# A change to a kernel

A Trainium2 kernel in raw Bass. Each change is traced through the code before it is run; then its result is given, and at the end why.

## The inputs

From the reference program:

~~~python
kernel_name = 'mk_prb_d1_jaxref_r8_92d24f'
~~~

The reference program's inputs, by name, type and shape:

~~~text
L0_attn_x: float32 [2, 1024, 128]
L0_attn_in_proj_w: float32 [4, 384, 128]
L0_attn_in_proj_b: float32 [4, 384]
L0_attn_out_proj_w: float32 [4, 128, 128]
L0_attn_out_proj_b: float32 [4, 128]
L0_attn_ffn1_w: float32 [4, 512, 128]
L0_attn_ffn1_b: float32 [4, 512]
L0_attn_ffn2_w: float32 [4, 128, 512]
L0_attn_ffn2_b: float32 [4, 128]
L0_attn_ln1_w: float32 [4, 128]
L0_attn_ln1_b: float32 [4, 128]
L0_attn_ln2_w: float32 [4, 128]
L0_attn_ln2_b: float32 [4, 128]
L0_attn_final_w: float32 [128]
L0_attn_final_b: float32 [128]
L0_ffn_router_w: float32 [128, 8]
L0_ffn_router_b: float32 [8]
L0_ffn_w1: float32 [8, 128, 512]
L0_ffn_b1: float32 [8, 512]
L0_ffn_w2: float32 [8, 512, 128]
L0_ffn_b2: float32 [8, 128]
~~~

## The kernel

This version passes the check below. Parts that the changes do not touch are left out, as marked.

~~~python
from contextlib import ExitStack
import concourse.bass as bass
from concourse import mybir
F32 = mybir.dt.float32
BF16 = mybir.dt.bfloat16
U32 = mybir.dt.uint32
ALU = mybir.AluOpType
ACT = mybir.ActivationFunctionType
AXX = mybir.AxisListType.X
ds = bass.ds
B, T, D, L, H, F, E = 2, 1024, 128, 4, 16, 512, 8
P = 128
HD = D // H
NT = B * T // P
TB = T // P
G = 4
UN = B * H // G
FT = F // P
ROWS = 64
# ... lines 20 to 24 left out
P1_GROUPS = []
for _i in range(TB):
# ... lines 27 to 50 stand in the diff
        def sem(name):
            return ctx.enter_context(nc.semaphore(name))
        def dram(name, shape, dt=F32):
            return nc.dram_tensor(name, shape, dt, kind="Internal").ap()
        PS = ctx.enter_context(nc.psum_tensor("PS", [P, 8, 512], F32))
        kst = dram("kst", [B, H, ROWS, T], BF16)
        qst = dram("qst", [B, H, ROWS, T], BF16)
        onum = dram("onum", [UN, G * HD, T])
        oden = dram("oden", [UN * G, T])
        orec = dram("orec", [UN * G, T])
# ... lines 61 to 68 stand in the diff
        b2e = sb("b2e", [E, D])
        finw = sb("finw", [P, 2, D])
        wA = sb("wA", [P, 3 * D + 4])
        wV = sb("wV", [P, D])
        wR = sb("wR", [P, 2, D])
        wB = sb("wB", [P, D + 2])
        NW = 2 * F + FT
        wE = [sb(f"wE{i}", [P, NW]) for i in range(3)]
        xin = sb("xin", [P, NT, D])
        xr = sb("xr", [P, NT, D])
        acc = sb("acc", [P, NT, D])
        xc = sb("xc", [P, NT, D])
        xn0T = sb("xn0T", [P, B, T])
        xnT = sb("xnT", [P, B, T])
# ... lines 83 to 98 left out
        OT = x32[:, :, 0, :]
        rT = x32[:, :, 1, :]
# ... lines 101 to 103 left out
        Kop = sb("Kop", [P, 2, 2, T], BF16)
        Qop = sb("Qop", [P, 2, 2, T], BF16)
        mx = sb("mx", [P, 2, TB, G, 2])
# ... lines 107 to 110 left out
        PR = sb("PR", [P, 4, 2, 512])
        osb = sb("osb", [P, 2, 512])
# ... lines 113 to 125 stand in the diff
        c_m = [sem(f"c_m{i}") for i in range(2)]
# ... lines 127 to 135 stand in the diff
        xv = x.rearrange("b (t p) d -> p (b t) d", p=P)
# ... lines 137 to 145 stand in the diff
        @block.sync
# ... lines 147 to 154 stand in the diff
                sp.dma_start(dst, src).then_inc(S["c_const"], 16)
            for b in range(B):
                for dst, src in ((kst, kcov), (qst, qcov)):
                    sp.dma_start(dst[b, :, 6 * HD:ROWS, :].rearrange("h r t -> h (r t)"), src)\
                        .then_inc(S["c_con"], 16)
# ... lines 160 to 167 left out
            def minus_max(U, par):
                sp.wait_ge(S["s_mrow"], U + 1 + CR_M)
                for h in range(G):
                    sp.dma_start(Qop[64 * (h % 2) + MROW:64 * (h % 2) + MROW + 3, par, h // 2, :],
                                 mrow[3 * h:3 * h + 3, par, :]).then_inc(c_m[par], 16)
            def outputs(u, U, qh):
                sp.wait_ge(S["s_oev"], 2 * U + qh + 1 + CR_OEV)
                cols = slice(512 * qh, 512 * qh + 512)
                for h in range(G):
                    sp.dma_start(onum[ds(u, 1), HD * h:HD * h + HD, cols].rearrange("u r t -> (u r) t"),
                                 osb[32 * h:32 * h + HD, qh, :]).then_inc(c_o[qh], 16)
                sp.dma_start(oden[ds(G * u, G), cols], osb[HD:P:32, qh, :]).then_inc(c_o[qh], 16)
            def stage(l, u, par, more):
                U = 8 * l + u
                minus_max(U, par)
                outputs(u, U, 0)
                if more:
                    sp.wait_ge(S["s_s2"], 24 * U + 16)
                    load(u + 2, U, par, 0)
# ... lines 187 to 192 stand in the diff
                for e in range(2):
                    sp.dma_start(wE[e][:, :], moe[ds(2 * l + e, 1), :, :].rearrange("l p n -> (l p) n"))\
                        .then_inc(S["c_wA"], 16)
                for b in range(B):
# ... lines 197 to 204 left out
                    if b == 0:
# ... lines 206 to 208 left out
                        sp.dma_start(wB[:, :], cB[ds(l, 1), :, NW:]
                                     .rearrange("l p n -> (l p) n")).then_inc(S["c_wB"], 16)
                        sp.dma_start(wE[2][:, :], cB[ds(l, 1), :, 0:NW]
                                     .rearrange("l p n -> (l p) n")).then_inc(S["c_wB"], 16)
                        sp.dma_start(wR[:, :, :], rA[ds(l, 1), 1:3, :].to_broadcast([P, 2, D]))\
                            .then_inc(S["c_wB"], 16)
# ... lines 215 to 240 stand in the diff
            sp.wait_ge(S["c_out"], 32)
        @block.gpsimd
        def _(pool):
# ... lines 244 to 250 left out
            def split(l, b, s):
                n = 4 * l + 2 * b + s
                pool.wait_ge(S["s_hi"], n + 1)
                pool.tensor_tensor(x32[:, b, s, :], x32[:, b, s, :], parts[:, 0, b, s, :], ALU.subtract)\
                    .then_inc(S["s_r"], 1)
# ... lines 256 to 263 stand in the diff
                                 vsb[:, ds(u, 1), :, :].rearrange("p u k (g e) -> p (u k) g e", g=G))\
                    .then_inc(S["s_vb"], 1)
            def max_parts(U, par):
                wait_apart(pool, S["s_negm"], U + 1)
                pool.tensor_copy(mp[:, par, :, :, 0], negm[:, par, :, :]).then_inc(S["s_mpool"], 1)
                pool.wait_ge(S["s_mpool"], 4 * U + 1)
                pool.tensor_tensor(mres[:, par, :, :], negm[:, par, :, :], mp[:, par, :, :, 0], ALU.subtract)\
                    .then_inc(S["s_mpool"], 1)
                wait_apart(pool, S["s_mpool"], 4 * U + 2)
                pool.tensor_copy(mp[:, par, :, :, 1], mres[:, par, :, :]).then_inc(S["s_mpool"], 1)
# ... lines 274 to 284 stand in the diff
                for h in range(2):
# ... lines 286 to 290 left out
                values(0, 0)
# ... lines 292 to 306 stand in the diff
        def _(act):
            act.sem_inc(S["s_exp"], CR_EXP)
# ... lines 309 to 317 stand in the diff
                    act.activation(dst[:, h, :], src, ACT.Identity, scale=w[0], bias=w[1]).then_inc(S["s_lnev"], 1)
            def gelu(l, c):
                m = CH * l + c
                for f in range(FT):
                    act.wait_ge(S["s_h"], 4 * m + f + 1)
# ... lines 323 to 329 stand in the diff
            def exps(U, t):
                n = P2_JOBS[t][3]
                for a in range(2):
                    c = 2 * t + a
                    act.wait_ge(S["s_s2"], 24 * U + c + 1)
                    if a == 0:
                        act.wait_ge(S["s_pv"], 12 * U + t - 1 + CR_PV)
                    act.activation(PR[:, 2 * (t % 2) + a, :, 0:n], PS[:, 2 * (c % 2):2 * (c % 2) + 2, 0:n], ACT.Exp)\
                        .then_inc(S["s_exp"], 1)
            def sums_out(U, qh):
# ... lines 340 to 355 stand in the diff
            act.activation(gT[:, :], PS[0:E, 4:8, :], ACT.Copy).then_inc(S["s_gT"], 1)
# ... lines 357 to 363 stand in the diff
                        act.wait_ge(S["s_q32"], n + 1)
# ... lines 365 to 402 stand in the diff
                    for f in range(FT):
# ... lines 404 to 462 stand in the diff
                if t == 0:
# ... lines 464 to 479 stand in the diff
                                pe.wait_ge(c_m[par], 64 * (nth + 1))
# ... lines 481 to 500 stand in the diff
                                 start=True, stop=True)
# ... lines 502 to 510 left out
            last.then_inc(S["s_a0p"], 1)
# ... lines 512 to 518 stand in the diff
                    for s in range(2):
# ... lines 520 to 525 left out
                    for t in range(TB):
                        last = pe.matmul(PS[:, 4 + 2 * b + t // 4, P * (t % 4):P * (t % 4) + P],
                                         xnT[:, b, P * t:P * t + P], wA[:, 2 * D:3 * D], start=True, stop=True)
                    last.then_inc(S["s_v"], 1)
# ... lines 530 to 574 stand in the diff
                for t in range(TB):
                    last = dve.bn_stats(st[:, h, t, :], src[:, TB * h + t, :])
                last.then_inc(S["s_lnst"], 1)
                wait_apart(dve, S["s_lnst"], idx + 1)
                for t in range(TB):
                    last = dve.bn_aggr(mv[:, h, t, :], st[:, h, t, :])
                last.then_inc(S["s_lnag"], 1)
                dve.wait_ge(S["s_lnag"], idx + 1)
                dve.tensor_scalar(ve[:, h, :], mv[:, h, :, 1], EPS, None, ALU.add).then_inc(S["s_lnve"], 1)
            def ln_apply(idx, h, src, dst):
                dve.wait_ge(S["s_lnrs"], idx + 1)
                for t in range(TB):
                    last = dve.tensor_scalar(dst[:, TB * h + t, :], src[:, TB * h + t, :], mv[:, h, t, 0:1],
                                             rstd[:, h, t:t + 1], ALU.subtract, ALU.mult)
                last.then_inc(S["s_lnxc"], 1)
# ... lines 590 to 615 stand in the diff
                    .then_inc(S["s_negm"], 1)
            for h in range(2):
# ... lines 618 to 624 stand in the diff
            dve.wait_ge(S["s_lg"], 1)
            for t in range(NT):
# ... lines 627 to 656 left out
            dve.wait_ge(S["s_ms"], 3)
# ... lines 658 to 664 stand in the diff
                for b in range(B):
# ... lines 666 to 672 left out
                    for a in range(2):
                        last = dve.tensor_tensor(
                            vsb[:, 4 * b:4 * b + 4, 4 * a:4 * a + 4, :].rearrange("p g k e -> p k g e"),
                            PS[:, 4 + 2 * b + a, :].rearrange("p (k g e) -> p k g e", k=4, g=4),
                            wV[:, :].rearrange("p (o g e) -> p o g e", o=1, g=4).to_broadcast([P, 4, 4, G * HD]),
                            ALU.add)
# ... lines 679 to 722 stand in the diff
                dve.wait_ge(S["s_lnxc"], 4 * L + 3 + h)
                o = xc[:, TB * h:TB * h + TB, :]
# ... lines 725 to 728 left out
                    dve.tensor_tensor(o, o, other, op).then_inc(S["s_fin"], 1)
                    dve.wait_ge(S["s_fin"], 4 * h + k + 1)
def bf16_bits(a):
    import numpy as np
    w = np.ascontiguousarray(a, np.float32).view(np.uint32).astype(np.uint64)
    return ((w + 0x7FFF + ((w >> 16) & 1)) >> 16).astype(np.uint16)
# ... lines 735 to 738 left out
    for _ in range(n):
# ... lines 740 to 742 left out
    return out
# ... lines 744 to 757 stand in the diff
    for h in range(H):
        pos = slopes[h].astype(np.float64) * np.arange(T)
# ... lines 760 to 764 left out
        kcon[h, 3:6] = one
# ... lines 766 to 772 stand in the diff
    import concourse.bacc as _bacc
# ... lines 774 to 783 left out
    layout = dict(
        x=a["a_x"],
        cA=cat([a["a_in_proj_w"].transpose(0, 2, 1), col(a["a_ln1_w"]), col(a["a_ln1_b"]),
                col(bi[:, 0:D]), col(bi[:, D:2 * D])], axis=2),
        rA=_np.stack([bi[:, 2 * D:], a["a_out_proj_b"], a["a_ffn2_b"]], axis=1),
        cB=cat([a["a_ffn1_w"].transpose(0, 2, 1), tiles(a["a_ffn2_w"].transpose(0, 2, 1)),
                a["a_ffn1_b"].reshape(L, FT, P).transpose(0, 2, 1),
                a["a_out_proj_w"].transpose(0, 2, 1), col(a["a_ln2_w"]), col(a["a_ln2_b"])], axis=2),
        moe=cat([a["m_w1"], tiles(a["m_w2"]), a["m_b1"].reshape(E, FT, P).transpose(0, 2, 1)], axis=2),
        router_w=a["m_router_w"],
        rb_b2=cat([_np.pad(a["m_router_b"], (0, D - E))[None], a["m_b2"]], axis=0),
        fin=_np.stack([a["a_final_w"], a["a_final_b"]]),
# ... lines 796 to 807 left out
~~~

## The check

Each version is built for the chip and then run in the instruction-level simulator with its race detector on. The run must end, and the outputs must be finite and agree with the reference within bounds. A version can fail by a data race, a semaphore race, a deadlock, NaN or inf, wrong values, a read of memory that it has not written, or a refusal by the build. The simulator fills memory that was never written with NaN and refuses most reads of bytes that still belong to an earlier tile. The race detector takes semaphore waits and drains, with what follows from them, as order. Queue order serves between TensorE's matmuls and transposes, except in the row-tile case below; on another engine it does not order a compute instruction's write after an earlier compute instruction's read, whatever the distance. It also counts as data races, when nothing orders them, two engines on one PSUM bank and 32-partition quadrant, reads included; two matmuls from different row tiles of one tiling mode into one bank and quadrant; and two Pool instructions in which different Q7 cores both read or both write the same 16 partitions, the cores being counted from each operand's start partition. A wait on an engine's compute instruction covers its earlier compute instructions. Most reads of SBUF or PSUM bytes last written under another tensor's name are refused, padding included.

## Change 1, to the kernel above

~~~diff
--- before.py
+++ after.py
@@ -27,24 +27,18 @@
     for _c in range(1 if _i < 4 else 2):
         P1_GROUPS.append((_i, _c, 512 * _c, min(512, P * (_i + 1) - 512 * _c)))
 P1N = G * len(P1_GROUPS)
-T_AFTER = 3
 P2_JOBS = [(qh, kt, max(512 * qh, P * kt), 512 * (qh + 1) - max(512 * qh, P * kt))
            for qh in range(2) for kt in range(4 * (qh + 1))]
 JOBN = len(P2_JOBS)
 JOB_AFTER = (3, 4, 4, 5, 6, 6, 7, 8, 8, 9, 10, 11)
-CH = 12
-def p1_places(with_turn):
-    places = {}
-    pos = 0
-    for g in range(len(P1_GROUPS)):
-        if with_turn and g == T_AFTER:
-            places["turn"] = pos
-            pos += 1
-        for h in range(G):
-            places[G * g + h] = pos
-            pos += 1
-    return places
-def build(nc, x, cA, rA, cB, moe, router_w, rb_b2, fin, ident, identb, iota, m1, m2, kcon, qcon, out):
+CH = 6
+SCH = 6
+TURN_AFTER = 1
+H_AFTER = (2, 4, 6, 8)
+GELU_AFTER = 9
+DIAG = [kt >= 4 * qh for qh, kt, _, _ in P2_JOBS]
+SELN = 2 * sum(DIAG)
+def build(nc, x, cA, rA, cB, moe, router_w, rb_b2, fin, ident, identb, iota, mask, kcon, qcon, out):
     with ExitStack() as ctx:
         def sb(name, shape, dt=F32):
             return ctx.enter_context(nc.sbuf_tensor(name, shape, dt))
@@ -61,8 +55,7 @@
         idf = sb("idf", [P, P])
         idb = sb("idb", [P, P], BF16)
         io8 = sb("io8", [P, E])
-        mk1 = sb("mk1", [P, 2, P], BF16)
-        mk2 = sb("mk2", [P, 2, P], BF16)
+        mkw = sb("mkw", [P, 512])
         mhalf = sb("mhalf", [P, TB])
         rw = sb("rw", [P, E])
         rb = sb("rb", [P, E])
@@ -113,13 +106,13 @@
         den = sb("den", [P, 2, P])
         hb = sb("hb", [P, 2, FT, 512])
         gcur = sb("gcur", [P, 2, NT])
-        names = """c_const c_x c_wA c_wB c_stg0 c_stg1 c_con c_den c_rec c_OT c_out
+        names = """c_const c_x c_wA c_wB c_stg0 c_stg1 c_con c_out
             s_lnst s_lnag s_lnve s_lnrs s_lnxc s_lnT s_lnev
             s_ms s_lgp s_lg s_v8 s_i8 s_gd s_ge s_g s_gate s_gTp s_gT s_a0p s_a0
             s_qk s_q32 s_v s_vev s_hi s_r s_mid s_lo s_bias
             s_p1 s_p1m s_negm s_mpool s_turn s_mrow s_vb
             s_s2 s_exp s_pv s_oev s_rc s_onT s_wo s_woev
-            s_h s_gelu s_y s_yev s_fin""".split()
+            s_h s_gelu s_y s_yev s_sh s_shev s_sg s_sy s_syev s_sel s_fin""".split()
         S = {n: sem(n) for n in names}
         c_ldl = [sem(f"c_ldl{i}") for i in range(2)]
         c_ldr = [sem(f"c_ldr{i}") for i in range(2)]
@@ -127,9 +120,12 @@
         c_o = [sem(f"c_o{i}") for i in range(2)]
         s_gc = sem("s_gc")
         passed = sem("passed")
+        c_den = [sem(f"c_den{b}") for b in range(B)]
+        c_rec = [sem(f"c_rec{b}") for b in range(B)]
+        c_OT = [sem(f"c_OT{b}") for b in range(B)]
         c_stg = [S["c_stg0"], S["c_stg1"]]
         ODMA = 16 * 5
-        CR_EXP, CR_PV, CR_OEV, CR_GELU, CR_Y, CR_YEV, CR_M = 2, 2, 1, 4, 2, 4, 1
+        CR_EXP, CR_PV, CR_OEV, CR_GELU, CR_Y, CR_YEV, CR_M, CR_SG, CR_SY = 2, 2, 1, 4, 2, 4, 1, 1, 1
         block = ctx.enter_context(nc.Block())
         kcov = kcon.bitcast(BF16).rearrange("h r t -> h (r t)")
         qcov = qcon.bitcast(BF16).rearrange("h r t -> h (r t)")
@@ -137,9 +133,8 @@
         ov = out.rearrange("b (t p) d -> p (b t) d", p=P)
         kun = kst.rearrange("b (g a j) r t -> (b g) (j r) a t", a=2, j=2)
         qun = qst.rearrange("b (g a j) r t -> (b g) (j r) a t", a=2, j=2)
-        stage_places, first_places = p1_places(True), p1_places(False)
-        turn_bank = 5 + stage_places["turn"] % 3
-        TURN = PS[:, turn_bank, :].bitcast(BF16)[0:3 * G, :]
+        TURN = PS[:, 7, :].bitcast(BF16)[0:3 * G, :]
+        x0 = xn0T[:, :, :].rearrange("p b t -> p (b t)")
         def wait_apart(eng, semaphore, value):
             eng.wait_ge(semaphore, value)
             eng.sem_inc(passed, 1)
@@ -147,8 +142,8 @@
         def _(sp):
             for h in range(2):
                 sp.dma_start(xin[:, TB * h:TB * h + TB, :], xv[:, TB * h:TB * h + TB, :]).then_inc(S["c_x"], 16)
-            for dst, src in ((idf[:, :], ident), (idb[:, :], identb.bitcast(BF16)), (io8[:, :], iota), (mk1[:, :, :], m1.bitcast(BF16)),
-                             (mk2[:, :, :], m2.bitcast(BF16)), (rw[:, :], router_w),
+            for dst, src in ((idf[:, :], ident), (idb[:, :], identb.bitcast(BF16)), (io8[:, :], iota), (mkw[:, :], mask),
+                             (rw[:, :], router_w),
                              (rb[:, :], rb_b2[0:1, 0:E].to_broadcast([P, E])),
                              (b2e[:, :], rb_b2[1:1 + E, :]),
                              (finw[:, :, :], fin.unsqueeze(0).to_broadcast([P, 2, D]))):
@@ -187,6 +182,18 @@
                     sp.wait_ge(S["s_s2"], 24 * U + 24)
                     load(u + 2, U, par, 1)
                 outputs(u, U, 1)
+            def normaliser(l, b):
+                rows = slice(UN * G // 2 * b, UN * G // 2 * (b + 1))
+                for qh in range(2):
+                    sp.wait_ge(c_o[qh], ODMA * (8 * l + 4 * b + 4) + ODMA)
+                sp.dma_start(den[:, b, :], oden[rows, :].rearrange("h (c n) -> (h c) n", n=P)).then_inc(c_den[b], 16)
+                sp.dma_start(OT[:, b, :], onum[4 * b:4 * b + 4, :, :].rearrange("u r t -> (u r) t"))\
+                    .then_inc(c_OT[b], 16)
+                sp.wait_ge(S["s_rc"], 2 * l + b + 1)
+                sp.dma_start(orec[rows, :].rearrange("h (c n) -> (h c) n", n=P), den[:, b, :])\
+                    .then_inc(c_rec[b], 16)
+                sp.wait_ge(c_rec[b], 16 * l + 16)
+                sp.dma_start(rT[:, b, :], orec[rows, :].unsqueeze(1).to_broadcast([H, HD, T])).then_inc(c_OT[b], 16)
             with sp.Fori(0, L, 1) as l:
                 sp.dma_start(wA[:, :], cA[ds(l, 1), :, :].rearrange("l p n -> (l p) n")).then_inc(S["c_wA"], 16)
                 sp.dma_start(wV[:, :], rA[ds(l, 1), 0, :].to_broadcast([P, D])).then_inc(S["c_wA"], 16)
@@ -215,26 +222,12 @@
                 with sp.Fori(0, UN // 2 - 1, 1) as i:
                     stage(l, 2 * i, 0, True)
                     stage(l, 2 * i + 1, 1, True)
-                stage(l, UN - 2, 0, False)
+                minus_max(8 * l + UN - 2, 0)
+                normaliser(l, 0)
+                outputs(UN - 2, 8 * l + UN - 2, 0)
+                outputs(UN - 2, 8 * l + UN - 2, 1)
                 stage(l, UN - 1, 1, False)
-                for qh in range(2):
-                    sp.wait_ge(c_o[qh], ODMA * (8 * l + 8) + ODMA)
-                for b in range(B):
-                    rows = slice(UN * G // 2 * b, UN * G // 2 * (b + 1))
-                    sp.dma_start(den[:, b, :], oden[rows, :].rearrange("h (c n) -> (h c) n", n=P))\
-                        .then_inc(S["c_den"], 16)
-                    sp.dma_start(OT[:, b, :], onum[4 * b:4 * b + 4, :, :].rearrange("u r t -> (u r) t"))\
-                        .then_inc(S["c_OT"], 16)
-                for b in range(B):
-                    rows = slice(UN * G // 2 * b, UN * G // 2 * (b + 1))
-                    sp.wait_ge(S["s_rc"], 2 * l + b + 1)
-                    sp.dma_start(orec[rows, :].rearrange("h (c n) -> (h c) n", n=P), den[:, b, :])\
-                        .then_inc(S["c_rec"], 16)
-                sp.wait_ge(S["c_rec"], 32 * l + 32)
-                for b in range(B):
-                    rows = slice(UN * G // 2 * b, UN * G // 2 * (b + 1))
-                    sp.dma_start(rT[:, b, :], orec[rows, :].unsqueeze(1).to_broadcast([H, HD, T]))\
-                        .then_inc(S["c_OT"], 16)
+                normaliser(l, 1)
             for h in range(2):
                 sp.wait_ge(S["s_fin"], 4 * h + 4)
                 sp.dma_start(ov[:, TB * h:TB * h + TB, :], xc[:, TB * h:TB * h + TB, :]).then_inc(S["c_out"], 16)
@@ -256,8 +249,9 @@
                 pool.wait_ge(S["s_mid"], n + 1)
                 pool.tensor_tensor(parts[:, 2, b, s, :], x32[:, b, s, :], parts[:, 1, b, s, :], ALU.subtract)\
                     .then_inc(S["s_lo"], 1)
-            def add_bias(row):
-                pool.tensor_tensor(xr[:, :, :], xr[:, :, :], wR[:, row:row + 1, :].to_broadcast([P, NT, D]), ALU.add)\
+            def add_bias(row, h):
+                half = xr[:, TB * h:TB * h + TB, :]
+                pool.tensor_tensor(half, half, wR[:, row:row + 1, :].to_broadcast([P, TB, D]), ALU.add)\
                     .then_inc(S["s_bias"], 1)
             def values(u, par):
                 pool.tensor_copy(vbuf[:, par, :, :, 0:HD],
@@ -274,11 +268,22 @@
                 pool.wait_ge(S["s_mpool"], 4 * U + 3)
                 pool.tensor_tensor(mp[:, par, :, :, 2], mres[:, par, :, :], mp[:, par, :, :, 1], ALU.subtract)\
                     .then_inc(S["s_mpool"], 1)
-            def stage(l, u, par):
+            def select(U, t):
+                for a in range(2):
+                    tile = PR[:, 2 * (t % 2) + a, :, 0:P]
+                    wait_apart(pool, S["s_exp"], 24 * U + 2 * t + a + 1 + CR_EXP)
+                    pool.affine_select(out=tile, in_=tile, compare_op=ALU.is_ge, fill=0.0, base=0,
+                                       pattern=[[0, 2], [1, P]], channel_multiplier=-1).then_inc(S["s_sel"], 1)
+            def stage(l, u, par, more=True):
                 U = 8 * l + u
-                wait_apart(pool, S["s_pv"], 12 * U + CR_PV)
-                values(u + 1, 1 - par)
-                max_parts(U + 1, 1 - par)
+                for t in range(JOBN):
+                    if DIAG[t]:
+                        select(U, t)
+                    if t == 4 and more:
+                        wait_apart(pool, S["s_pv"], 12 * U + CR_PV)
+                        values(u + 1, 1 - par)
+                if more:
+                    max_parts(U + 1, 1 - par)
             for h in range(2):
                 rstd_of(h, h)
             with pool.Fori(0, L, 1) as l:
@@ -292,15 +297,17 @@
                 max_parts(8 * l, 0)
                 pool.wait_ge(S["c_wB"], 48 * (l + 1))
                 pool.wait_ge(S["s_lnxc"], 4 * l + 4)
-                add_bias(0)
+                for h in range(2):
+                    add_bias(0, h)
                 with pool.Fori(0, UN // 2 - 1, 1) as i:
                     stage(l, 2 * i, 0)
                     stage(l, 2 * i + 1, 1)
                 stage(l, UN - 2, 0)
+                stage(l, UN - 1, 1, False)
                 for h in range(2):
                     rstd_of(4 * l + 4 + h, h)
-                pool.wait_ge(S["s_lnxc"], 4 * l + 6)
-                add_bias(1)
+                    pool.wait_ge(S["s_lnxc"], 4 * l + 5 + h)
+                    add_bias(1, h)
             for h in range(2):
                 rstd_of(4 * L + 2 + h, h)
         @block.scalar
@@ -309,9 +316,10 @@
             act.sem_inc(S["s_oev"], CR_OEV)
             act.sem_inc(S["s_gelu"], CR_GELU)
             act.sem_inc(S["s_mrow"], CR_M)
-            def ln_out(idx, h, dst, w):
+            act.sem_inc(S["s_sg"], CR_SG)
+            def ln_out(idx, h, bank, dst, w):
                 act.wait_ge(S["s_lnT"], idx + 1)
-                src = PS[:, 4 + 2 * h:6 + 2 * h, :]
+                src = PS[:, bank:bank + 2, :]
                 if w is None:
                     act.activation(dst[:, h, :], src, ACT.Copy).then_inc(S["s_lnev"], 1)
                 else:
@@ -323,7 +331,7 @@
                     if f == 0:
                         act.wait_ge(S["s_y"], m - 1 + CR_Y)
                     act.activation(hb[:, c % 2, f, :], PS[:, f, :], ACT.Gelu,
-                                   bias=wE[c // 4][:, 2 * F + f:2 * F + f + 1]).then_inc(S["s_gelu"], 1)
+                                   bias=wE[min(c, 2)][:, 2 * F + f:2 * F + f + 1]).then_inc(S["s_gelu"], 1)
             def turn_out(U, par):
                 act.wait_ge(S["s_turn"], U + 1)
                 act.activation(mrow[:, par, :], TURN, ACT.Copy).then_inc(S["s_mrow"], 1)
@@ -340,16 +348,21 @@
                 act.wait_ge(S["s_pv"], 12 * U + (4, 12)[qh] + CR_PV)
                 act.wait_ge(c_o[qh], ODMA * U + ODMA)
                 act.activation(osb[:, qh, :], PS[:, 4, :], ACT.Copy).then_inc(S["s_oev"], 1)
-            def stage(l, u, par):
+            def stage(l, u, par, i=None):
                 U = 8 * l + u
                 turn_out(U, par)
                 for t in range(JOBN):
                     exps(U, t)
                     if t == 5:
                         sums_out(U, 0)
+                    if t == GELU_AFTER and i is not None:
+                        m = SCH * l + u
+                        act.wait_ge(S["s_shev"], 4 * m + 4)
+                        act.wait_ge(S["s_sy"], m + CR_SY)
+                        act.activation(hb[:, 1, :, :], hb[:, 0, :, :], ACT.Gelu).then_inc(S["s_sg"], 1)
                 sums_out(U, 1)
             for h in range(2):
-                ln_out(h, h, xn0T, None)
+                ln_out(h, h, 4 + 2 * h, xn0T, None)
             act.wait_ge(S["s_gd"], 1)
             act.activation(ge[:, :], gd[:, :], ACT.Exp).then_inc(S["s_ge"], 1)
             act.wait_ge(S["s_gTp"], 1)
@@ -357,7 +370,7 @@
             with act.Fori(0, L, 1) as l:
                 act.wait_ge(S["c_wA"], 64 * (l + 1))
                 for h in range(2):
-                    ln_out(4 * l + 2 + h, h, xnT, (wA[:, 3 * D:3 * D + 1], wA[:, 3 * D + 1:3 * D + 2]))
+                    ln_out(4 * l + 2 + h, h, 4 + 2 * h, xnT, (wA[:, 3 * D:3 * D + 1], wA[:, 3 * D + 1:3 * D + 2]))
                 for b in range(B):
                     for s in range(2):
                         n = 4 * l + 2 * b + s
@@ -365,38 +378,40 @@
                         act.activation(parts[:, 0, b, s, :], x32[:, b, s, :], ACT.Copy).then_inc(S["s_hi"], 1)
                         act.wait_ge(S["s_r"], n + 1)
                         act.activation(parts[:, 1, b, s, :], x32[:, b, s, :], ACT.Copy).then_inc(S["s_mid"], 1)
-                for c in range(8):
+                for c in range(2):
                     gelu(l, c)
                 with act.Fori(0, UN // 2 - 1, 1) as i:
-                    stage(l, 2 * i, 0)
-                    stage(l, 2 * i + 1, 1)
+                    stage(l, 2 * i, 0, i)
+                    stage(l, 2 * i + 1, 1, i)
                 stage(l, UN - 2, 0)
                 stage(l, UN - 1, 1)
                 act.wait_ge(S["c_wB"], 48 * (l + 1))
                 for h in range(2):
-                    ln_out(4 * l + 4 + h, h, xnT, (wB[:, D:D + 1], wB[:, D + 1:D + 2]))
-                for c in range(8, 12):
-                    gelu(l, c)
+                    ln_out(4 * l + 4 + h, h, 5, xnT, (wB[:, D:D + 1], wB[:, D + 1:D + 2]))
+                    for c in range(2 + 2 * h, 4 + 2 * h):
+                        gelu(l, c)
         @block.tensor
         def _(pe):
             pe.sem_inc(S["s_pv"], CR_PV)
             pe.sem_inc(S["s_y"], CR_Y)
-            def ln_turn(idx, h, src):
+            pe.sem_inc(S["s_sy"], CR_SY)
+            def ln_turn(idx, h, bank, src):
                 pe.wait_ge(S["s_lnxc"], idx + 1)
                 for t in range(TB):
-                    last = pe.transpose(PS[:, 4 + 2 * h + t // 4, P * (t % 4):P * (t % 4) + P], src[:, TB * h + t, :],
+                    last = pe.transpose(PS[:, bank + t // 4, P * (t % 4):P * (t % 4) + P], src[:, TB * h + t, :],
                                         idf[:, :])
                 last.then_inc(S["s_lnT"], 1)
             def expert_h(l, c, src):
                 m = CH * l + c
-                w = wE[c // 4]
-                tok = src[:, (c % 4) // 2, 512 * (c % 2):512 * (c % 2) + 512]
+                w = wE[min(c, 2)]
+                n = 3 if c < 2 else c - 2
+                tok = src[:, n // 2, 512 * (n % 2):512 * (n % 2) + 512]
                 for f in range(FT):
                     pe.wait_ge(S["s_gelu"], 4 * m - 4 + f + 1 + CR_GELU)
                     pe.matmul(PS[:, f, :], w[:, P * f:P * f + P], tok, start=True, stop=True).then_inc(S["s_h"], 1)
             def expert_y(l, c):
                 m = CH * l + c
-                w = wE[c // 4]
+                w = wE[min(c, 2)]
                 pe.wait_ge(S["s_gelu"], 4 * m + 4 + CR_GELU)
                 pe.wait_ge(S["s_yev"], m + CR_YEV)
                 for j in range(4):
@@ -404,59 +419,49 @@
                         last = pe.matmul(PS[:, 4, P * j:P * j + P], hb[:, c % 2, f, P * j:P * j + P],
                                          w[:, F + P * f:F + P * f + P], start=(f == 0), stop=(f == FT - 1))
                 last.then_inc(S["s_y"], 1)
-            def p1_group(U, par, g, places):
+            def p1_group(U, par, g):
                 i, c, k0, n = P1_GROUPS[g]
-                diag = P * i >= k0 and P * i < k0 + n
                 for h in range(G):
                     k = G * g + h
-                    pos = places[k]
-                    if pos >= 3:
-                        before = next(q for q, p in places.items() if p == pos - 3)
-                        if before == "turn":
-                            pe.wait_ge(S["s_mrow"], U - 1 + 1 + CR_M)
-                        else:
-                            pe.wait_ge(S["s_p1m"], P1N * U + before + 1)
-                    elif "turn" in places:
-                        pe.wait_ge(S["s_negm"], U)
+                    if k >= 2:
+                        pe.wait_ge(S["s_p1m"], P1N * U + k - 1)
                     a, j = h // 2, h % 2
-                    bank = 5 + pos % 3
                     r = slice(ROWS * j, ROWS * j + MROW)
-                    rr = slice(ROWS * j, ROWS * j + ROWS)
-                    last = pe.matmul(PS[:, bank, 0:n], Qop[r, par, a, P * i:P * i + P], Kop[r, par, a, k0:k0 + n],
-                                     start=True, stop=not diag)
-                    if diag:
-                        for cc in range(2):
-                            o = n - P + 64 * cc
-                            last = pe.matmul(PS[:, bank, o:o + 64], mk1[rr, cc, :], idb[rr, rr],
-                                             start=False, stop=(cc == 1))
-                    last.then_inc(S["s_p1"], 1)
+                    pe.matmul(PS[:, 5 + k % 2, 0:n], Qop[r, par, a, P * i:P * i + P], Kop[r, par, a, k0:k0 + n],
+                              start=True, stop=True).then_inc(S["s_p1"], 1)
             def operands(n, par, half):
                 pe.wait_ge((c_ldl, c_ldr)[half][par], 32 * (n + 1))
-            def turn(U, par, more):
+            def turn(U, par, m):
                 pe.wait_ge(S["s_mpool"], 4 * U + 4)
-                if more:
-                    pe.wait_ge(S["s_p1m"], P1N * U + P1N + 1 +
-                               next(k for k, p in stage_places.items() if p == stage_places["turn"] - 3))
+                if m is not None:
+                    pe.wait_ge(S["s_syev"], m + CR_SY)
                 for i in range(TB):
                     last = pe.transpose(TURN[:, P * i:P * i + P],
                                         mp[:, par, i, :, :].rearrange("p g c -> p (g c)"), idb[:, :])
                 last.then_inc(S["s_turn"], 1)
+            def stage_h(U, m, par, i, f):
+                if f == 0:
+                    pe.wait_ge(S["s_mrow"], U + 1 + CR_M)
+                else:
+                    pe.wait_ge(S["s_shev"], 4 * m + f)
+                pe.matmul(PS[:, 7, :], wE[par][:, P * f:P * f + P], x0[:, ds(512 * i, 512)],
+                          start=True, stop=True).then_inc(S["s_sh"], 1)
+            def stage_y(m, par):
+                pe.wait_ge(S["s_sg"], m + 1 + CR_SG)
+                for j in range(4):
+                    for f in range(FT):
+                        last = pe.matmul(PS[:, 7, P * j:P * j + P], hb[:, 1, f, P * j:P * j + P],
+                                         wE[par][:, F + P * f:F + P * f + P], start=(f == 0), stop=(f == FT - 1))
+                last.then_inc(S["s_sy"], 1)
             def p2_scores(U, par, t):
                 qh, kt, q0, n = P2_JOBS[t]
                 for a in range(2):
                     c = 2 * t + a
                     pe.wait_ge(S["s_exp"], 24 * U + c - 1 + CR_EXP)
-                    diag = P * kt >= 512 * qh
                     for j in range(2):
                         rr = slice(ROWS * j, ROWS * j + ROWS)
                         last = pe.matmul(PS[:, 2 * (c % 2) + j, 0:n], Kop[rr, par, a, P * kt:P * kt + P],
-                                         Qop[rr, par, a, q0:q0 + n], start=True, stop=not diag)
-                    if diag:
-                        for cc in range(2):
-                            for j in range(2):
-                                rr = slice(ROWS * j, ROWS * j + ROWS)
-                                last = pe.matmul(PS[:, 2 * (c % 2) + j, 64 * cc:64 * cc + 64], mk2[rr, cc, :],
-                                                 idb[rr, rr], start=False, stop=(cc == 1))
+                                         Qop[rr, par, a, q0:q0 + n], start=True, stop=True)
                     last.then_inc(S["s_s2"], 1)
             def p2_values(U, par, t):
                 qh, kt, q0, n = P2_JOBS[t]
@@ -464,16 +469,30 @@
                     pe.wait_ge(S["s_vb"], U + 1)
                 if kt == 0:
                     pe.wait_ge(S["s_oev"], 2 * U + qh + CR_OEV)
-                pe.wait_ge(S["s_exp"], 24 * U + 2 * t + 2 + CR_EXP)
+                if DIAG[t]:
+                    pe.wait_ge(S["s_sel"], SELN * U + 2 * sum(DIAG[:t + 1]))
+                else:
+                    pe.wait_ge(S["s_exp"], 24 * U + 2 * t + 2 + CR_EXP)
                 for h in range(G):
                     last = pe.matmul(PS[32 * h:32 * h + 32, 4, q0 - 512 * qh:512], vbuf[:, par, kt, h, :],
                                      PR[:, 2 * (t % 2) + h // 2, h % 2, 0:n],
                                      start=(kt == 0), stop=(kt == 4 * qh + 3))
                 last.then_inc(S["s_pv"], 1)
-            def stage(l, u, par, nth, more):
+            def stage(l, u, par, nth, i=None, more=True, m_turn=None):
                 U = 8 * l + u
+                m = SCH * l + u
                 nxt = nth + par
-                def jobs(g):
+                for g in range(len(P1_GROUPS)):
+                    if more:
+                        if g == 0:
+                            operands(nxt, 1 - par, 0)
+                        if g == 4:
+                            operands(nxt, 1 - par, 1)
+                        p1_group(U + 1, 1 - par, g)
+                    if g == TURN_AFTER:
+                        turn(U, par, m if i is not None else m_turn)
+                    if i is not None and g in H_AFTER:
+                        stage_h(U, m, par, i, H_AFTER.index(g))
                     for t in range(JOBN):
                         if JOB_AFTER[t] == g:
                             if t == 0:
@@ -481,20 +500,21 @@
                             p2_scores(U, par, t)
                             if t >= 1:
                                 p2_values(U, par, t - 1)
-                for g in range(len(P1_GROUPS)):
-                    if g == T_AFTER:
-                        turn(U, par, more)
-                    if more:
-                        if g == 0:
-                            operands(nxt, 1 - par, 0)
-                        if g == 4:
-                            operands(nxt, 1 - par, 1)
-                        p1_group(U + 1, 1 - par, g, stage_places)
-                    jobs(g)
+                    if not more and g == 6:
+                        attention_out(l, 0)
+                if i is not None:
+                    stage_y(m, par)
                 p2_values(U, par, JOBN - 1)
-            pe.wait_ge(S["c_const"], 16 * 9)
+            def attention_out(l, b):
+                pe.wait_ge(S["c_wB"], 48 * (l + 1))
+                pe.wait_ge(S["s_onT"], 2 * l + b + 1)
+                for t in range(TB):
+                    last = pe.matmul(PS[:, 5 + t // 4, P * (t % 4):P * (t % 4) + P],
+                                     OT[:, b, P * t:P * t + P], wB[:, 0:D], start=True, stop=True)
+                last.then_inc(S["s_wo"], 1)
+            pe.wait_ge(S["c_const"], 16 * 8)
             for h in range(2):
-                ln_turn(h, h, xr)
+                ln_turn(h, h, 4 + 2 * h, xr)
             pe.wait_ge(S["s_lnev"], 2)
             for t in range(NT):
                 last = pe.matmul(PS[:, 4, E * t:E * t + E], xn0T[:, t // TB, P * (t % TB):P * (t % TB) + P], rw[:, :],
@@ -512,7 +532,7 @@
             pe.wait_ge(S["s_a0"], 1)
             with pe.Fori(0, L, 1) as l:
                 for h in range(2):
-                    ln_turn(4 * l + 2 + h, h, xc)
+                    ln_turn(4 * l + 2 + h, h, 4 + 2 * h, xc)
                 pe.wait_ge(S["c_wA"], 64 * (l + 1))
                 for b in range(B):
                     pe.wait_ge(S["s_lnev"], 4 * l + 3 + b)
@@ -530,45 +550,36 @@
                 pe.wait_ge(S["s_vev"], 2 * l + 2)
                 pe.wait_ge(S["s_q32"], 4 * l + 4)
                 expert_h(l, 0, xn0T)
-                for c in range(1, 4):
-                    expert_h(l, c, xn0T)
-                    expert_y(l, c - 1)
                 operands(4 * l, 0, 0)
-                for c in range(4, 8):
-                    expert_h(l, c, xn0T)
-                    for g in range(3 * (c - 4), 3 * (c - 4) + 3):
-                        if g == 4:
-                            operands(4 * l, 0, 1)
-                        p1_group(8 * l, 0, g, first_places)
-                    expert_y(l, c - 1)
-                expert_y(l, 7)
-                wait_apart(pe, S["s_yev"], 12 * l + 8 + CR_YEV)
+                for g in range(len(P1_GROUPS)):
+                    if g == 4:
+                        operands(4 * l, 0, 1)
+                        expert_y(l, 0)
+                        expert_h(l, 1, xn0T)
+                    p1_group(8 * l, 0, g)
+                    if g == 8:
+                        expert_y(l, 1)
+                pe.wait_ge(S["s_p1m"], P1N * (8 * l + 1))
+                wait_apart(pe, S["s_yev"], CH * l + 2 + CR_YEV)
                 with pe.Fori(0, UN // 2 - 1, 1) as i:
-                    stage(l, 2 * i, 0, 4 * l + i, True)
-                    stage(l, 2 * i + 1, 1, 4 * l + i, True)
-                stage(l, UN - 2, 0, 4 * l + 3, True)
-                stage(l, UN - 1, 1, 4 * l + 3, False)
+                    stage(l, 2 * i, 0, 4 * l + i, i)
+                    stage(l, 2 * i + 1, 1, 4 * l + i, i)
+                stage(l, UN - 2, 0, 4 * l + 3, m_turn=SCH * l + SCH)
+                stage(l, UN - 1, 1, 4 * l + 3, more=False)
                 pe.wait_ge(S["s_oev"], 16 * l + 16 + CR_OEV)
-                pe.wait_ge(S["c_wB"], 48 * (l + 1))
-                for b in range(B):
-                    pe.wait_ge(S["s_onT"], 2 * l + b + 1)
-                    for t in range(TB):
-                        last = pe.matmul(PS[:, 2 * b + t // 4, P * (t % 4):P * (t % 4) + P],
-                                         OT[:, b, P * t:P * t + P], wB[:, 0:D], start=True, stop=True)
-                    last.then_inc(S["s_wo"], 1)
                 for h in range(2):
-                    ln_turn(4 * l + 4 + h, h, xc)
-                pe.wait_ge(S["s_lnev"], 4 * l + 5)
-                expert_h(l, 8, xnT)
-                for c in range(9, 12):
-                    if c == 10:
-                        pe.wait_ge(S["s_lnev"], 4 * l + 6)
-                    expert_h(l, c, xnT)
-                    expert_y(l, c - 1)
-                expert_y(l, 11)
+                    if h == 1:
+                        attention_out(l, 1)
+                    ln_turn(4 * l + 4 + h, h, 5, xc)
+                    pe.wait_ge(S["s_lnev"], 4 * l + 5 + h)
+                    expert_h(l, 2 + 2 * h, xnT)
+                    expert_h(l, 3 + 2 * h, xnT)
+                    expert_y(l, 2 + 2 * h)
+                    expert_y(l, 3 + 2 * h)
         @block.vector
         def _(dve):
             dve.sem_inc(S["s_yev"], CR_YEV)
+            dve.sem_inc(S["s_syev"], CR_SY)
             for qh in range(2):
                 dve.sem_inc(c_o[qh], ODMA)
             def ln_stats(idx, h, src, dst):
@@ -590,26 +601,45 @@
             def expert_out(l, c):
                 m = CH * l + c
                 dve.wait_ge(S["s_y"], m + 1 + CR_Y)
-                if c < 8:
-                    dve.wait_ge(S["s_yev"], m - 3 + CR_YEV)
+                if c < 2:
+                    dve.wait_ge(S["s_yev"], m + CR_YEV)
                     for j in range(4):
-                        t = 4 * (c % 4) + j
+                        t = 12 + j
                         last = dve.scalar_tensor_tensor(out=acc[:, t, :], in0=PS[:, 4, P * j:P * j + P],
-                                                        scalar=gcur[:, c // 4, t:t + 1], in1=acc[:, t, :],
+                                                        scalar=gcur[:, c, t:t + 1], in1=acc[:, t, :],
                                                         op0=ALU.mult, op1=ALU.add)
                 else:
-                    t = 4 * (c % 4)
+                    t = 4 * (c - 2)
                     last = dve.tensor_tensor(xr[:, t:t + 4, :], PS[:, 4, :].rearrange("p (t d) -> p t d", t=4),
                                              xr[:, t:t + 4, :], ALU.add)
                 last.then_inc(S["s_yev"], 1)
+            def stage_h_out(m, par, f):
+                dve.wait_ge(S["s_sh"], 4 * m + f + 1)
+                if f == 0:
+                    dve.wait_ge(S["s_sg"], m + CR_SG)
+                dve.tensor_scalar(hb[:, 0, f, :], PS[:, 7, :], wE[par][:, 2 * F + f:2 * F + f + 1], None, ALU.add)\
+                    .then_inc(S["s_shev"], 1)
+            def stage_y_out(m, par, i):
+                dve.wait_ge(S["s_sy"], m + 1 + CR_SY)
+                dve.wait_ge(S["s_syev"], m + CR_SY)
+                for j in range(4):
+                    a = acc[:, ds(4 * i + j, 1), :].rearrange("p t d -> p (t d)")
+                    last = dve.scalar_tensor_tensor(out=a, in0=PS[:, 7, P * j:P * j + P],
+                                                    scalar=gcur[:, par, ds(4 * i + j, 1)], in1=a,
+                                                    op0=ALU.mult, op1=ALU.add)
+                last.then_inc(S["s_syev"], 1)
             def maxima(U, par, g):
                 i, c, k0, n = P1_GROUPS[g]
                 for h in range(G):
                     k = G * g + h
-                    dve.wait_ge(S["s_p1"], P1N * U + k + 1)
-                    bank = 5 + places[k] % 3
-                    dve.tensor_reduce(mx[:, par, i, h, c:c + 1], PS[:, bank, 0:n], AXX, ALU.max)\
-                        .then_inc(S["s_p1m"], 1)
+                    chunk = PS[:, 5 + k % 2, 0:n]
+                    if k0 + n == P * (i + 1):
+                        wait_apart(dve, S["s_p1"], P1N * U + k + 1)
+                        dve.tensor_tensor_reduce(chunk, chunk, mkw[:, 512 - n:512], 1.0, -3.0e38, ALU.add, ALU.max,
+                                                 mx[:, par, i, h, c:c + 1]).then_inc(S["s_p1m"], 1)
+                    else:
+                        dve.wait_ge(S["s_p1"], P1N * U + k + 1)
+                        dve.tensor_reduce(mx[:, par, i, h, c:c + 1], chunk, AXX, ALU.max).then_inc(S["s_p1m"], 1)
             def neg_max(U, par):
                 dve.wait_ge(S["s_p1m"], P1N * U + P1N)
                 dve.tensor_reduce(negm[:, par, :, :], mx[:, par, :, :, :], AXX, ALU.max, negate=True)\
@@ -618,7 +648,7 @@
                 dve.wait_ge(S["c_x"], 16 * 2)
                 ln_stats(h, h, xin, xr)
                 ln_apply(h, h, xin, xr)
-            dve.wait_ge(S["c_const"], 16 * 9)
+            dve.wait_ge(S["c_const"], 16 * 8)
             dve.wait_ge(S["s_lgp"], 1)
             dve.tensor_tensor(lg[:, :, :], PS[:, 4, 0:NT * E].rearrange("p (t e) -> p t e", e=E),
                               rb[:, :].unsqueeze(1).to_broadcast([P, NT, E]), ALU.add).then_inc(S["s_lg"], 1)
@@ -658,7 +688,7 @@
             with dve.Fori(0, L, 1) as l:
                 for h in range(2):
                     if h == 0:
-                        dve.wait_ge(S["s_yev"], 12 * l + CR_YEV)
+                        dve.wait_ge(S["s_yev"], CH * l + CR_YEV)
                     ln_stats(4 * l + 2 + h, h, xr, xc)
                     ln_apply(4 * l + 2 + h, h, xr, xc)
                 dve.wait_ge(S["c_wA"], 64 * (l + 1))
@@ -679,44 +709,54 @@
                     last.then_inc(S["s_vev"], 1)
                 dve.tensor_copy(gcur[:, :, :], gate[:, :, ds(2 * l, 2)].rearrange("p t e -> p e t")).then_inc(s_gc, 1)
                 dve.wait_ge(s_gc, l + 1)
-                places = first_places
-                for c in range(3):
-                    expert_out(l, c)
-                for c in range(4, 8):
-                    for g in range(3 * (c - 4), 3 * (c - 4) + 3):
-                        maxima(8 * l, 0, g)
-                    expert_out(l, c - 1)
+                for g in range(len(P1_GROUPS)):
+                    maxima(8 * l, 0, g)
+                    if g == 5:
+                        expert_out(l, 0)
+                    if g == 10:
+                        expert_out(l, 1)
                 neg_max(8 * l, 0)
-                expert_out(l, 7)
-                places = stage_places
-                def stage(u, par):
+                def stage(u, par, i=None):
+                    m = SCH * l + u
                     for g in range(len(P1_GROUPS)):
                         maxima(8 * l + u + 1, 1 - par, g)
+                        if i is not None and g in H_AFTER:
+                            stage_h_out(m, par, H_AFTER.index(g))
+                        if i is None and g == 3:
+                            reciprocals(0)
                     neg_max(8 * l + u + 1, 1 - par)
+                    if i is not None:
+                        stage_y_out(m, par, i)
+                def reciprocals(b):
+                    dve.wait_ge(c_den[b], 16 * l + 16)
+                    dve.reciprocal(den[:, b, :], den[:, b, :]).then_inc(S["s_rc"], 1)
+                def attention_out(b):
+                    half = xr[:, TB * b:TB * b + TB, :]
+                    dve.wait_ge(S["s_wo"], 2 * l + b + 1)
+                    dve.wait_ge(S["s_bias"], 4 * l + b + 1)
+                    dve.tensor_tensor(half, PS[:, 5:7, :].rearrange("p a (t d) -> p (a t) d", d=D), half, ALU.add)\
+                        .then_inc(S["s_woev"], 1)
+                    dve.wait_ge(S["s_woev"], 2 * l + b + 1)
+                    ln_stats(4 * l + 4 + b, b, xr, xc)
+                    ln_apply(4 * l + 4 + b, b, xr, xc)
+                def normalise(b):
+                    dve.wait_ge(c_OT[b], 32 * l + 32)
+                    dve.tensor_tensor(OT[:, b, :], OT[:, b, :], rT[:, b, :], ALU.mult).then_inc(S["s_onT"], 1)
                 with dve.Fori(0, UN // 2 - 1, 1) as i:
-                    stage(2 * i, 0)
-                    stage(2 * i + 1, 1)
+                    stage(2 * i, 0, i)
+                    stage(2 * i + 1, 1, i)
                 stage(UN - 2, 0)
-                dve.wait_ge(S["c_den"], 32 * l + 32)
+                normalise(0)
+                attention_out(0)
+                reciprocals(1)
+                normalise(1)
                 for b in range(B):
-                    dve.reciprocal(den[:, b, :], den[:, b, :]).then_inc(S["s_rc"], 1)
-                dve.wait_ge(S["c_OT"], 64 * l + 64)
-                for b in range(B):
-                    dve.tensor_tensor(OT[:, b, :], OT[:, b, :], rT[:, b, :], ALU.mult).then_inc(S["s_onT"], 1)
-                dve.wait_ge(S["s_bias"], 2 * l + 1)
-                for b in range(B):
-                    dve.wait_ge(S["s_wo"], 2 * l + b + 1)
-                    dve.tensor_tensor(xr[:, TB * b:TB * b + TB, :],
-                                      PS[:, 2 * b:2 * b + 2, :].rearrange("p a (t d) -> p (a t) d", d=D),
-                                      xr[:, TB * b:TB * b + TB, :], ALU.add).then_inc(S["s_woev"], 1)
-                for h in range(2):
-                    dve.wait_ge(S["s_woev"], 2 * l + h + 1)
-                    ln_stats(4 * l + 4 + h, h, xr, xc)
-                    ln_apply(4 * l + 4 + h, h, xr, xc)
-                dve.wait_ge(S["s_bias"], 2 * l + 2)
-                for c in range(8, 12):
-                    expert_out(l, c)
-            dve.wait_ge(S["s_yev"], 12 * L + CR_YEV)
+                    dve.wait_ge(S["s_bias"], 4 * l + 3 + b)
+                    for c in range(2 + 2 * b, 4 + 2 * b):
+                        expert_out(l, c)
+                    if b == 0:
+                        attention_out(1)
+            dve.wait_ge(S["s_yev"], CH * L + CR_YEV)
             for h in range(2):
                 ln_stats(4 * L + 2 + h, h, xr, xc)
                 ln_apply(4 * L + 2 + h, h, xr, xc)
@@ -744,14 +784,9 @@
 def constants():
     import numpy as np
     one = bf16_bits(1.0)
-    big = -1.0e30
-    r = np.arange(64)
-    m1 = np.zeros((2, 64, 2, P), np.float32)
-    m2 = np.zeros((2, 64, 2, P), np.float32)
-    for c in range(2):
-        pos = 64 * c + r[:, None]
-        m1[:, :, c, :] = np.where(pos > np.arange(P)[None, :], big, 0.0)
-        m2[:, :, c, :] = np.where(np.arange(P)[None, :] > pos, big, 0.0)
+    pos = np.arange(P)
+    mask = np.zeros((P, 512), np.float32)
+    mask[:, 512 - P:] = np.where(pos[None, :] > pos[:, None], -1.0e30, 0.0)
     kcon = np.zeros((H, 16, T), np.uint16)
     qcon = np.zeros((H, 16, T), np.uint16)
     slopes = (2.0 ** (-0.5 * np.arange(1, H + 1))).astype(np.float32)
@@ -766,7 +801,7 @@
         kcon[h, 8:11] = one
     return dict(ident=np.eye(P, dtype=np.float32), identb=bf16_bits(np.eye(P)),
                 iota=np.tile(np.arange(E, dtype=np.float32), (P, 1)),
-                m1=bf16_bits(m1.reshape(P, 2, P)), m2=bf16_bits(m2.reshape(P, 2, P)),
+                mask=mask,
                 kcon=kcon.reshape(H, 16, T), qcon=qcon.reshape(H, 16, T))
 def kernel(**inputs):
     import numpy as _np
~~~

### Trace

1. The diff in order.
   - Constants: `CH` 12→6, `SCH`, `TURN_AFTER`, `H_AFTER`, `GELU_AFTER`, `DIAG`, `SELN`; `p1_places` goes.
   - `mk1`/`mk2` become `mkw` [P,512].
   - Semaphores: `s_sh s_shev s_sg s_sy s_syev s_sel` are new, and `c_den`, `c_rec`, `c_OT` are split per batch.
   - `TURN` moves to bank 7, and `x0` is a view of `xn0T`.
   - sync: eight constants instead of nine, and `normaliser(l, b)`.
   - gpsimd: half-size `add_bias`, `select` over `PR`, a longer `stage`.
   - scalar: a whole-`hb` Gelu inside `stage`, and `ln_out` with a bank.
   - tensor: phase 1 on banks 5 and 6, `stage_h`/`stage_y` on bank 7, no mask matmuls, `attention_out` on banks 5 and 6.
   - vector: masked maxima by `tensor_tensor_reduce`, `stage_h_out`, `stage_y_out`, per-batch normalisation.
   - Host: `mask` replaces `m1` and `m2`.

2. Constants. The list has ident, identb, iota, mask, router_w, rb, b2e and finw: 8 DMAs. Both waits are `16 * 8`. `mkw` is written by DMA before the DVE's wait on `c_const`. The count agrees.

3. Counts. Groups number 4 + 8 = 12, so `P1N` = 48. Diagonal jobs are t=0..3 (qh 0) and kt 4..7 of qh 1, which are t=8..11: 8 jobs, `SELN` = 16. `select` adds two per diagonal job. `p2_values` at t=0 waits 16U+2 and at t=11 waits 16U+16. These agree.

4. Bank 7, trip m=0. `turn(0)` waits `s_syev` ≥ 1, met by the initial increment. `stage_h` f=0 waits `s_mrow` ≥ 2, so `turn_out(0)` has read TURN. f=1..3 wait `s_shev` 1..3, after the DVE read. `stage_y` waits `s_sg` ≥ 2, behind all four `s_shev`. The next turn (m=1) waits `s_syev` ≥ 2. In unit UN-2 the turn waits 6l+7, the sixth `stage_y_out`. In unit UN-1 the turn follows PE waits on `s_exp` of unit UN-2, and the Act queue placed `turn_out` of that unit earlier. Bank 7 closes.

5. Does the in-stage Gelu deadlock? At t=9 Act waits `s_shev` 4m+4. DVE gets there after maxima g=8, and PE issues f=3 at g=8. Scores for t=10 need `s_exp` 24U+21 and 24U+22, both supplied by exps through t=9, before the Gelu. `stage_y` comes after group 11. No cycle is seen.

6. `hb` reuse. `stage_h_out` f=0 waits `s_sg` m+1, the previous Gelu's read of `hb[:, 0]`. Act waits `s_sy` m+1 before rewriting `hb[:, 1]`. For m=0, expert 1's reads of `hb[:, 1]` precede `s_yev`, on which PE waited before the stages, and Act's Gelu waits on later PE work. Closed.

7. Phase-1 banks within one unit. PE writes `PS[:, 5 + k % 2, 0:n]`. For `k >= 2` it waits `s_p1m` ≥ 48U+k-1, so the reader of k-2 has finished. k=2 needs 48U+1. k=47 needs 48U+46, which proves maxima 0..45 only. Maxima 46 (bank 5) and 47 (bank 6) remain open when PE issues k=47.

8. What orders k=0 and k=1 of the next unit against those two reads? For `k < 2` there is no wait in `p1_group`. The removed code had `elif "turn" in places: pe.wait_ge(S["s_negm"], U)`, which put the first chunks of a unit behind the previous unit's `neg_max`, hence behind all its maxima. That wait left with the block.

9. First stage of a layer. Unit 8l's scores are followed by `pe.wait_ge(S["s_p1m"], P1N * (8 * l + 1))`. With l=0 that is 48, all maxima of unit 0. So `stage(0)`, which writes unit 1's k=0, is closed.

10. Second stage, U=1, writing unit 2. In stage 0, PE issued unit 1's k=47 at g=11, having waited `s_p1m` ≥ 94. After it come:
    - scores t=11, waiting `s_exp`;
    - values t=10, waiting `s_sel`;
    - `stage_y(0)`, waiting `s_sg` ≥ 2;
    - values t=11, waiting `s_sel` ≥ 16.
    
    Then stage 1, g=0: `operands`, then unit 2's k=0 into bank 5. No wait here names `s_p1m` ≥ 95 or `s_negm` ≥ 2.

11. Could one of them cover the DVE transitively?
    - `s_exp`: Act's waits in stage 0 are `s_turn`, `s_s2`, `s_pv`, `c_o`, and at t=9 `s_shev` 4; the DVE issues that add after maxima g=8, ahead of g=9..11.
    - `s_sg`: the same Gelu, the same point.
    - `s_sel`: Pool's select for t=11 stands before `max_parts(1)`, which is the instruction that waits on `s_negm` ≥ 2.
    - `operands`: those loads are issued by sync after `s_mrow`, `s_oev` and `s_s2` of unit 0. The body of `load` is left out; the visible waits on its path do not reach the end of unit 1's maxima.
    
    `turn(1)` does wait `s_mpool` ≥ 8, behind `neg_max(1)`, but it sits after g=1. k=2's wait on 97 also comes after k=0 and k=1 have been issued.

12. So PE's write of unit 2, k=0 has no printed order after the DVE's masked maximum of unit 1, k=46, both in bank 5 over all quadrants; k=1 and 47 repeat it in bank 6. That DVE instruction also writes `chunk` back. The Trainium skill's PSUM page says hardware does not arbitrate a TensorE write against a VectorE access in one bank and quadrant, and that software must guard by bank. Later stages that still run phase 1 show the same gap.

13. Exp without a mask. Scores of future keys now reach `ACT.Exp` and are zeroed after. The steepest slope is 2^-0.5, and over 127 positions the bias, if it grows towards later keys, is 89.8, above about 88.7 where fp32 exp overflows. A few corner elements could become inf before `fill=0.0` replaces them. The bias-building lines are partly left out, and such an inf would not reach PE because of `s_sel`. This is a second risk, on the way rather than in an output.

14. `attention_out(l, 0)` at g=6 of the last stage uses banks 5 and 6 after `s_onT`, which DVE raises after all maxima: closed. Batch 1's waits `s_onT` 2l+2. Its write follows expert work that already waited on `s_lnev`, so the layer-norm reads of banks 5 and 6 are done.

15. Forecast: the removed `s_negm` wait leaves a PSUM write unordered with a DVE read and write in every later phase-1 stage, whatever the timing. That ranks above a possible transient inf. A data race on banks 5 and 6 is expected.

Verdict before the run: it fails with a data race (chance of passing: 10 in 100).

### Result

The version produced NaN or inf.

~~~text
NonfiniteError: dt.float32@PS_set:[[4096, 128], [1, 1024]]_acted has 18 nonfinite elements, 0.01373291015625%
~~~

## Trying a fix

Step 13 found it: in `exps`, 18 of 128 × 1024 `ACT.Exp` results from the `PS` pair overflow before `select`. The row shift must exceed the diagonal maximum; a mask offset supplies it and cancels in normalisation. Step 12's unordered bank reuse is mended too.

~~~diff
--- before.py
+++ after.py
@@ -487,4 +487,5 @@
                         if g == 0:
                             operands(nxt, 1 - par, 0)
+                            pe.wait_ge(S["s_p1m"], P1N * (U + 1))
                         if g == 4:
                             operands(nxt, 1 - par, 1)
@@ -787,5 +788,5 @@
     pos = np.arange(P)
     mask = np.zeros((P, 512), np.float32)
-    mask[:, 512 - P:] = np.where(pos[None, :] > pos[:, None], -1.0e30, 0.0)
+    mask[:, 512 - P:] = np.where(pos[None, :] > pos[:, None], -1.0e30, 32.0)
     kcon = np.zeros((H, 16, T), np.uint16)
     qcon = np.zeros((H, 16, T), np.uint16)
~~~

The shift lies between the true maximum and 32 above it, and at least 32 above the diagonal block's causal maximum. A future exponent falls from about 90 to 58, while each denominator stays near 1e-14 or more. The added `s_p1m` wait needs only maxima whose scores were issued in the preceding stage, so it closes no cycle. An aliasing or ordering fault in left-out lines may still show. Chance of passing: 72 in 100.

The patched version passed the check.

The run confirms that the shifted maximum removes the overflow on these inputs; the patched version was not run on a chip. It cures the fault by lowering the exponents by up to 32, and keeps `select` and the rest of the change. It is no bound for every input. The added `s_p1m` wait was not tested alone, so the race is not shown by a run; it also holds k=0 for maximum 47, where maximum 46 would do.

## Why change 1 failed

The rule comes from the check: an inf in an ACT result fails it, even where a later fill replaces the element. Before the change, mask matmuls under `if diag:` put about -1.0e30 on future keys in PSUM, ahead of `ACT.Exp`. The row maximum covers causal keys only, so nothing else bounded the future ones.

As the code reads, `p2_values` waits on `s_sel`, after the fill replaced those elements, so this inf would reach no output. Here the checker alone objects (not run on a chip).

The trace in hindsight. Step 15 went wrong by ranking. Step 13 had the real cause, but step 15 called it "a possible transient inf" and set it below the race. That ranking assumed that an inf overwritten before use would hardly count, although the check counts NaN or inf on the way.

Step 11's list of Act's waits leaves out `s_sy`; in stage 0 the initial increment meets that wait, so it orders nothing more.

Step 13 also left the growth as an "if". The printed `pos = slopes[h].astype(np.float64) * np.arange(T)` gives a bias linear in position (its sign stands in lines left out), and the removed mask stood ahead of Exp to hide exactly these keys. Unit 0 likely holds the steepest head, so its job t=0 can meet the overflow already in the first stage. The race of steps 7 to 12 needs unit 2's first chunk, one stage later.

That race is a sound reading: for U=2 nothing printed orders k=0 behind maximum 46. The patched version waits there for `P1N * (U + 1)`, which is 96 in stage 1 and covers both open maxima. No run shows the race reported.

To carry over. When a causal mask is moved from before an exponential to after it, bound the exponent of the masked elements with the real slopes and distance and the spread of the scores: an inf that a later fill overwrites still fails this check, and it may come before a race in a later stage.
